# A change to a kernel

A Trainium2 kernel in raw Bass. Each change is traced through the code before it is run; then its result is given, and at the end why.

## The inputs

The reference program's inputs, by name, type and shape:

~~~text
L0_attn_hidden_states: float32 [1, 1024, 256]
L0_attn_Wq: float32 [256, 256]
L0_attn_Wk: float32 [256, 64]
L0_attn_Wv: float32 [256, 64]
L0_attn_Wo: float32 [256, 256]
L0_ffn_gate_w: float32 [60, 256]
L0_ffn_shared_gate_w: float32 [1, 256]
L0_ffn_w13: float32 [60, 352, 256]
L0_ffn_w2: float32 [60, 256, 176]
L0_ffn_se_gate_up_w: float32 [1408, 256]
L0_ffn_se_down_w: float32 [256, 704]
L0_c: float32 [1, 256]
L0_wmod: float32 [256, 1536]
~~~

## The kernel

This version passes the check below. Parts that the changes do not touch are left out, as marked.

~~~python
import concourse.bass as bass
from concourse import mybir
from contextlib import ExitStack
def adaln_layer(nc, x_in, cos_in, sin_in, c_in, wmod_in, wqkv_in, wo_in, wr_in, segu_in, sedn_in,
                w13_in, w2_in, w2any_in, h2rows, ychoice, out):
    f32, bf16, i32, u32 = mybir.dt.float32, mybir.dt.bfloat16, mybir.dt.int32, mybir.dt.uint32
    ALU, ACT, AX = mybir.AluOpType, mybir.ActivationFunctionType, mybir.AxisListType
    S, D = x_in.shape
    P = 128
    NT, NC = S // P, D // P
    HD, NH, NG = 16, 16, 4
    HP = 32
# ... lines 13 to 17 left out
    NE, TOPK = 60, 4
    W1 = w13_in.shape[2]
    I13 = (W1 - D) // NC
    I = I13 // 2
    OWN = 112
    SHARED = I - OWN
    ISH = segu_in.shape[1] // 2
    SHH = ISH // 2
# ... lines 26 to 28 left out
    EPS = 1e-5
# ... lines 30 to 33 left out
    U = 2 * NG
    LEAD = NT + 2
    STEPS = U * NT
    Q_FILL, O_FILL = [4 * NT + 3], []
    fills = 4 * LEAD + 1
    for n in range(STEPS):
        half = 2 * (n + LEAD < STEPS)
# ... lines 41 to 44 left out
        if n % NT == NT - 2 and n < STEPS - 2:
            fills += 1
            Q_FILL.append(fills)
# ... lines 48 to 54 stand in the diff
    with ctx:
        def sb(name, shape, dt=f32):
            return ctx.enter_context(nc.sbuf_tensor(name, shape, dt))
        def ps(name, shape):
            return ctx.enter_context(nc.psum_tensor(name, shape, f32))
        def sem(name):
            return ctx.enter_context(nc.semaphore(name))
        x = sb("x", [P, NT, D])
        xh = sb("xh", [P, NT, D])
# ... lines 64 to 66 left out
        QT = sb("QT", [P, NP, S], bf16)
        QSB = sb("QSB", [P, NT, NH, AR], bf16)
        QTB = sb("QTB", [P, 2, 2, 512], bf16)
        KT = sb("KT", [P, NG, S], bf16)
# ... lines 71 to 77 left out
        MOD = sb("MOD", [P, 2, D])
        modc = sb("modc", [P, 6, NC])
        wide = sb("wide", [P, NC * 6 * D])
        wqkv = sb("wqkv", [P, NC, QKV])
        wo = sb("wo", [P, NC, D])
        wr = sb("wr", [P, NC, NE + 1])
# ... lines 84 to 95 left out
        stats = sb("stats", [P, NT, 6])
        mv = sb("mv", [P, NT, 2])
        veps = sb("veps", [P, NT])
        mhalf = sb("mhalf", [P, NT])
        minus1 = sb("minus1", [P, 16])
        rstd = sb("rstd", [P, NT])
# ... lines 102 to 111 left out
        sgate = sb("sgate", [P, 2, NT])
# ... lines 113 to 120 left out
        QTf = QT[:, :, :].rearrange("p h s -> p (h s)").bitcast(f32)
        rt = [v[:, 0:16 * (NH + NG) * 4].rearrange("p (k t n) -> p k t n", k=4, t=4)
              for v in (QTf, hT[:, :, :].rearrange("p c s -> p (c s)"))]
        small = wqkv[:, :, :].rearrange("p c n -> p (c n)")
        grid = NT * NE
        probs = SC[:, 0:grid].rearrange("p (t e) -> p t e", t=NT)
        slot = SC[:, grid:2 * grid].rearrange("p (t e) -> p t e", t=NT)
        mask = SC[:, :].bitcast(bf16)[:, 4 * grid:5 * grid].rearrange("p (t e) -> p t e", t=NT)
        gt = SC[:, 3 * grid:3 * grid + NE * (NT - 1)].rearrange("p (e k) -> p e k", e=NE)
        gtmp = small[:, 0:2 * D].rearrange("p (k n) -> p k n", k=2)
        wog = wide[:, 0:NC * D].rearrange("p (c n) -> p c n", c=NC)
# ... lines 132 to 139 stand in the diff
        by_row = KT[:, :, :].rearrange("p g s -> p (g s)").rearrange("p (i r) -> p i r", r=P)
        by_block = hTf.bitcast(bf16)[:, 0:NT * TOPK * NB].rearrange("p (i b) -> p i b", b=NB)
        values = qkv[:, :, :].rearrange("p t n -> p (t n)").bitcast(bf16)[:, 0:NT * TOPK * 2 * NB].rearrange("p (i v b) -> p i v b", v=2, b=NB)
# ... lines 143 to 154 left out
        shg = wide[:, 0:ISH]
# ... lines 156 to 159 left out
        EP = [ps(f"EP{p}", [P, 2, 512]) for p in range(2)]
# ... lines 161 to 163 left out
        BANK = [EP[0][:, 0], EP[0][:, 1], EP[1][:, 0], EP[1][:, 1], M2[:, 0], M2[:, 1], PV[:, :], M3[:, :]]
        MR = [BANK[4], BANK[5], BANK[7]]
        ld_x, ld_c, ld_rope, ld_mod = [sem("ld_x0"), sem("ld_x1")], sem("ld_c"), sem("ld_rope"), [sem("ld_mod0"), sem("ld_mod1")]
        ld_qkv, ld_wo, ld_wr, ld_sh = sem("ld_qkv"), sem("ld_wo"), sem("ld_wr"), sem("ld_sh")
        ld_w = [sem(f"ld_w{r}") for r in range(RING // 2)]
        s_eq, s_one, s_lo, s_hi, s_cells, s_read, s_tab = (sem(n) for n in ("s_eq", "s_one", "s_lo", "s_hi", "s_cells", "s_read", "s_tab"))
        h2_st, s_zero, m_next, s_over = sem("h2_st"), sem("s_zero"), sem("m_next"), sem("s_over")
        s_ident, s_const, s_iota, s_pad, s_rstd, s_va, s_ks = (sem(n) for n in ("s_ident", "s_const", "s_iota", "s_pad", "s_rstd", "s_va", "s_ks"))
        s_ec, s_crep, s_mod, s_modev, s_modc, s_mod1 = (sem(n) for n in ("s_ec", "s_crep", "s_mod", "s_modev", "s_modc", "s_mod1"))
        s_var, s_h, s_tr, s_trev = (sem(n) for n in ("s_var", "s_h", "s_tr", "s_trev"))
        s_qkv, s_qkvev, s_rope, s_split, s_qs, s_qa = (sem(n) for n in ("s_qkv", "s_qkvev", "s_rope", "s_split", "s_qs", "s_qa"))
        s_kb, s_qb, s_neg, s_negh, s_div, s_rsum, s_minus1 = (sem(n) for n in ("s_kb", "s_qb", "s_neg", "s_negh", "s_div", "s_rsum", "s_minus1"))
        s_qk, s_qkA, s_turn, s_k1, s_ropes = (sem(n) for n in ("s_qk", "s_qkA", "s_turn", "s_k1", "s_ropes"))
        s_k0 = sem("s_k0")
        m_fill, m_free, a_free, s_negm = sem("m_fill"), sem("m_free"), sem("a_free"), sem("s_negm")
        e_fill, e_done, pv_step = sem("e_fill"), sem("e_done"), sem("pv_step")
        s_at, s_atev, s_wog, s_ao, s_x1 = (sem(n) for n in ("s_at", "s_atev", "s_wog", "s_ao", "s_x1"))
        s_var2, s_h2, s_tr2, s_tr2ev = (sem(n) for n in ("s_var2", "s_h2", "s_tr2", "s_tr2ev"))
        s_lg, s_ld, s_pe, s_mask, s_rank, s_cnt, s_slot = (sem(n) for n in ("s_lg", "s_ld", "s_pe", "s_mask", "s_rank", "s_cnt", "s_slot"))
        s_gate, s_up, s_silu, s_shh, s_shtr, s_shT, s_dn, s_sh = (sem(n) for n in ("s_gate", "s_up", "s_silu", "s_shh", "s_shtr", "s_shT", "s_dn", "s_sh"))
        xg_ld, y_st = [sem(f"xg_ld{b}") for b in range(XBUFS)], [sem(f"y_st{b}") for b in range(BUFS)]
# ... lines 185 to 191 stand in the diff
        QK = [(0, "K", 0, 0), (0, "Q", 0, 0), (0, "Q", 0, 2), (0, "K", 0, 2), (0, "Q", 0, 4), (0, "Q", 0, 6),
              (1, "K", 0, 0), (1, "K", 0, 2), (0, "K", 1, 0), (0, "K", 1, 2), (1, "K", 1, 0), (1, "K", 1, 2),
              (1, "Q", 0, 0), (1, "Q", 0, 2), (1, "Q", 0, 4), (1, "Q", 0, 6)]
# ... lines 195 to 198 left out
        tt1 = slice(NT // 2, NT)
# ... lines 200 to 206 left out
        def rope_parts(h, lo=0, hi=NH + NG):
            tt = slice(4 * h, 4 * h + 4)
# ... lines 209 to 212 left out
        def qk_evac(item, bank):
            h, kind, part, j = item
            dst = QT if kind == "Q" else (KT, KTB)[part]
# ... lines 216 to 218 left out
        def _(sp):
            wm = wmod_in.rearrange("(c p) n -> p c n", p=P)
            for h in range(2):
                sp.dma_start(x[:, 4 * h:4 * h + 4, :],
                             x_in[512 * h:512 * h + 512, :].rearrange("(t p) d -> p t d", p=P)).then_inc(ld_x[h], 16)
                if h == 0:
                    sp.dma_start(ccol[:, 0, :], c_in).then_inc(ld_c, 16)
                    sp.dma_start(wmod[:, :, 0:2 * D], wm[:, :, 0:2 * D]).then_inc(ld_mod[0], 16)
            sp.dma_start(wqkv[:, :, :], wqkv_in.rearrange("(c p) n -> p c n", p=P)).then_inc(ld_qkv, 16)
            sp.dma_start(cosr[:, :, :], cos_in).then_inc(ld_rope, 16)
            sp.dma_start(sinr[:, :, :], sin_in).then_inc(ld_rope, 16)
            sp.dma_start(wmod[:, :, 2 * D:6 * D], wm[:, :, 2 * D:6 * D]).then_inc(ld_mod[1], 16)
            sp.dma_start(wo[:, :, :], wo_in.rearrange("(c p) n -> p c n", p=P)).then_inc(ld_wo, 16)
            sp.dma_start(wr[:, :, :], wr_in.rearrange("(c p) n -> p c n", p=P)).then_inc(ld_wr, 16)
            sp.dma_start(segu[:, :, :], segu_in.rearrange("(c p) n -> p c n", p=P)).then_inc(ld_sh, 16)
            sp.dma_start(sedn[:, 0:NSC - 1, :],
                         sedn_in[0:(NSC - 1) * P, :].rearrange("(c p) n -> p c n", p=P)).then_inc(ld_sh, 16)
            sp.dma_start(sedn[0:SLAST, NSC - 1, :], sedn_in[(NSC - 1) * P:ISH, :]).then_inc(ld_sh, 16)
            def load_pair(e, k):
                sp.dma_start(w13[:, k:k + 2, :], w13_in[bass.ds(e, 2), :, :].rearrange("e p n -> p e n")).then_inc(ld_w[k // 2], 16)
                sp.dma_start(w2[:, k // 2, :], w2_in[bass.ds(e * SHARED, 2 * SHARED), :]).then_inc(ld_w[k // 2], 16)
            for k in range(0, RING, 2):
# ... lines 241 to 247 stand in the diff
                    load_pair(e + 6, (k + 6) % RING)
            def overflow_weights(b, done):
                x = sp.value_load(ovei[0:1, bass.ds(b, 1)], min_val=0, max_val=NE - 1)
                sp.dma_start(w13[:, 0, 0:W1 - D], w13_in[bass.ds(x, 1), :, 0:W1 - D].rearrange("e p n -> p (e n)")).then_inc(done, 16)
                sp.dma_start(w13[0:OWN, 0, W1 - D:W1], w2any_in[bass.ds(x * I, OWN), :]).then_inc(done, 16)
                sp.dma_start(w2[0:SHARED, 0, :], w2any_in[bass.ds(x * I + OWN, SHARED), :]).then_inc(done, 16)
# ... lines 254 to 258 left out
            sp.wait_ge(s_over, 1)
            for e in range(NE - RING, NE - 6):
                expert(e, e % RING)
            sp.wait_ge(m_y, NE - RING + 2)
            overflow_weights(0, ld_w[0])
            nov = sp.value_load(novi[0:1, 0:1], min_val=1, max_val=MAXOV)
            with sp.If(nov > 1):
                with sp.Fori(1, nov) as b:
                    sp.wait_ge(m_yev, b + NE)
                    overflow_weights(b, o_ld)
            for b in range(1, BUFS):
                sp.wait_ge(y_st[b], 16 * (NE // BUFS))
            sp.wait_ge(y_st[0], nov * 16 + 16 * (NE // BUFS))
            for t in range(NT):
                sp.dma_start(YG[t], ychoice[TOPK * P * t:TOPK * P * (t + 1), :].rearrange("(p k) n -> p k n", k=TOPK)).then_inc(s_yg[t], 16)
            for t in range(NT):
                by_pool = sum(p <= t for p in POOL_TILES)
                if t in POOL_TILES:
                    sp.wait_ge(s_finp, by_pool)
                else:
                    sp.wait_ge(s_fin, t + 1 - by_pool)
                sp.dma_start(out[t * P:(t + 1) * P, :], x[:, t, :]).then_inc(out_st, 16)
            sp.wait_ge(out_st, 16 * NT)
        @block.gpsimd
        def _(pool):
# ... lines 284 to 296 left out
            for h in range(2):
                pool.wait_ge(s_const, 3)
                pool.wait_ge(s_var, h + 1)
                pool.tensor_tensor(rstd[:, 4 * h:4 * h + 4], veps[:, 4 * h:4 * h + 4], mhalf[:, 0:4], ALU.pow).then_inc(s_rstd, 1)
# ... lines 301 to 307 left out
            def parts_of_q_in_B(h):
                tt = slice(4 * h, 4 * h + 4)
                pool.tensor_copy(QSB[:, tt, :, 0:HD], q_part(h, 0))
                pool.tensor_tensor(QSB[:, tt, :, HD:BM], residual(h, 0), q_part(h, 2), ALU.subtract).then_inc(s_qb, 1)
            def minus_max(u):
# ... lines 313 to 317 left out
                pool.tensor_tensor(part[:, :, :, BM + 1], negm[:, u % 2], part[:, :, :, BM], ALU.subtract).then_inc(s_negm, 1)
            def divide(u):
# ... lines 320 to 322 left out
                pool.wait_ge(a_free, 2 * u + 3)
# ... lines 324 to 326 left out
                pool.tensor_tensor(AT[:, 4 * qh:4 * qh + 4, 4 * HD * g:4 * HD * (g + 1)].rearrange("p t (j d) -> p t j d", j=4),
                                   o[:, :, :, 0:HD], rsum[:, u % 2].unsqueeze(3).to_broadcast([P, 4, 4, HD]), ALU.mult).then_inc(s_div, 1)
# ... lines 329 to 331 left out
            def then(ins):
                turned[0] += 1
                ins.then_inc(s_turn, 1)
                pool.wait_ge(s_turn, turned[0])
# ... lines 336 to 346 left out
            pool.tensor_tensor(residual(1, NH), residual(1, NH), k_parts(KSA, 1, 0, 1), ALU.subtract).then_inc(s_k1, 1)
# ... lines 348 to 357 left out
            pool.tensor_tensor(q1, q1, q_part(1, 0), ALU.subtract).then_inc(s_qs, 1)
# ... lines 359 to 363 left out
            for h in range(2):
                tt = slice(4 * h, 4 * h + 4)
                pool.tensor_copy(VA[:, tt, :, 0:HD],
                                 qkv[:, tt, (NH + NG) * HD:].rearrange("p t (g d) -> p t g d", g=NG)).then_inc(s_va, 1)
# ... lines 368 to 379 left out
            pool.iota(numbers[:, 0:NB + BUFS - 1].rearrange("p (a b) -> p a b", b=BUFS), pattern=[[0, (NB + BUFS - 1) // BUFS], [P, BUFS]],
                      base=S * TOPK, channel_multiplier=1).then_inc(s_iota, 1)
            pool.wait_ge(s_iota, 5)
            pool.tensor_copy(apart[:, :], numbers[:, 0:NB + BUFS - 1]).then_inc(s_iota, 1)
            for u in range(U - 1):
                minus_max(u + 1)
                divide(u)
            for h in range(2):
# ... lines 388 to 393 stand in the diff
                pool.tensor_tensor(values[:, ch, 0, :], by_block[:, ch, :], iotaf[:, ch].unsqueeze(2).to_broadcast([P, 16, NB]), ALU.mult).then_inc(s_hi, 1)
            def rows_of(e, b, done):
                pool.indirect_dma_start(out=XG[b], out_offset=None, in_=h2rows,
                                        in_offset=bass.IndirectOffsetOnAxis(ap=tab[:, 0, e:e + 1], axis=0),
                                        bounds_check=S - 1, oob_is_err=False).then_inc(done, 16)
# ... lines 399 to 405 stand in the diff
            pool.wait_ge(s_sh, EARLY)
            pool.tensor_tensor(x[:, 0:EARLY, :], x[:, 0:EARLY, :], SH[:, 0:EARLY, :], ALU.add).then_inc(s_base, 1)
# ... lines 408 to 418 left out
            with pool.If(nov > 1):
                with pool.Fori(1, nov) as i:
# ... lines 421 to 424 left out
                    pool.tensor_tensor(spare, late[:, :, 1:n + 1], nil, ALU.add).then_inc(m_next, 1)
                    pool.wait_ge(m_next, i * 2 - 1)
                    pool.tensor_tensor(late[:, :, 0:n], spare, nil, ALU.add).then_inc(m_next, 1)
# ... lines 428 to 433 left out
            pool.wait_ge(s_base, 1)
            for n, t in enumerate(POOL_TILES):
                pool.wait_ge(s_weighted, TOPK * (n + 1))
                for k in range(TOPK):
                    ins = pool.tensor_tensor(x[:, t, :], x[:, t, :], YG[t][:, k, :], ALU.add)
                    if k < TOPK - 1:
                        ins.then_inc(s_acc, 1)
                        pool.wait_ge(s_acc, n * (TOPK - 1) + k + 1)
                ins.then_inc(s_finp, 1)
        @block.scalar
        def _(act):
            act.wait_ge(ld_c, 16)
            nc.scalar.activation(ccol[:, 1, :], ccol[:, 0, :], ACT.Exp, scale=-1.0).then_inc(s_ec, 1)
            def modulated(dst, bank, tp, k):
                for c in range(NC):
                    ins = nc.scalar.activation(dst[:, c, 256 * tp:256 * tp + 256].rearrange("p (t n) -> p t n", t=2),
                                               bank.rearrange("p (t c n) -> p t c n", t=2, c=NC)[:, :, c, :], ACT.Identity,
                                               scale=modc[:, k + 1, c:c + 1], bias=modc[:, k, c:c + 1])
                return ins
            act.wait_ge(s_modc, 1)
            def rows_T1(tp):
                act.wait_ge(s_tr, tp + 1)
                modulated(hT, BANK[3 + tp], tp, 0).then_inc(s_trev, 1)
# ... lines 457 to 460 left out
            for t in range(NT):
# ... lines 462 to 471 left out
                nc.scalar.activation(qkv[:, t, :], BANK[(7 + t) % 8][:, 0:QKV], ACT.Copy).then_inc(s_qkvev, 1)
            def qk(n):
                act.wait_ge(s_qk, n + 1)
                dst, src = qk_evac(QK[n], BANK[n % 4])
                nc.scalar.activation(dst, src, ACT.Copy).then_inc(s_qkA, 1)
# ... lines 477 to 489 left out
            nc.scalar.activation(q_part(1, 0), q1, ACT.Copy).then_inc(s_qs, 1)
# ... lines 491 to 495 left out
            nc.scalar.activation(q_part(1, 2), q1, ACT.Copy).then_inc(s_qs, 1)
# ... lines 497 to 500 left out
            def take_B(u):
                act.wait_ge(m_fill, Q_FILL[u])
                src = MR[(Q_FILL[u] - 1) % 3].bitcast(bf16).rearrange("p (j s) -> p j s", j=2)
                nc.scalar.activation(QTB[0:AR + BR, u % 2], src[0:AR + BR], ACT.Copy).then_inc(a_free, 1)
            def take_output(u):
                act.wait_ge(m_fill, O_FILL[u])
                nc.scalar.activation(OT[:, :], MR[(O_FILL[u] - 1) % 3], ACT.Copy).then_inc(a_free, 1)
            def take_sums(u):
                act.wait_ge(pv_step, NT * (u + 1))
                if u:
                    act.wait_ge(s_div, u)
                nc.scalar.activation(OT[:, :], PV[:, :], ACT.Copy).then_inc(s_atev, 1)
            def attention_T(tp):
                act.wait_ge(s_at, tp + 1)
                for c in range(NC):
                    ins = nc.scalar.activation(hT[:, c, 256 * tp:256 * tp + 256].rearrange("p (t n) -> p t n", t=2),
                                               BANK[AT_BANK[tp]].rearrange("p (t c n) -> p t c n", t=2, c=NC)[:, :, c, :], ACT.Copy)
                ins.then_inc(s_trev, 1)
            def rows_T2(tp):
                act.wait_ge(s_tr2, tp + 1)
                modulated(h2T, BANK[H2_BANK[tp]], tp, 3).then_inc(s_tr2ev, 1)
            def router_exp(h):
                act.wait_ge(s_ld, h + 1)
                tt = slice(4 * h, 4 * h + 4)
                nc.scalar.activation(probs[:, tt, :], probs[:, tt, :], ACT.Exp).then_inc(s_pe, 1)
            take_B(0)
            later_mod(1)
            for n in range(STEPS):
                u, s = divmod(n, NT)
                if s == NT - 1 and n < STEPS - 1:
                    take_B(u + 1)
                if s == 2 and u:
                    take_output(u - 1)
                for p in range(2):
                    act.wait_ge(e_fill, 2 * n + p + 1)
                    if n >= 3 and p == 0:
                        act.wait_ge(pv_step, n - 2)
# ... lines 538 to 558 stand in the diff
                    act.wait_ge(s_dn, t)
                nc.scalar.activation(shT[:, 0:4, :], BANK[4].rearrange("p (c n) -> p c n", c=4), ACT.Copy)
                nc.scalar.activation(shT[:, 4, :], BANK[5][:, 0:P], ACT.Copy)
                nc.scalar.activation(shT[0:SLAST, 5, :], BANK[5][0:SLAST, P:2 * P], ACT.Copy).then_inc(s_shT, 1)
            def shared_silu(t):
                act.wait_ge(s_gate, t + 1)
# ... lines 565 to 573 stand in the diff
                shared_evac(t - 1)
# ... lines 575 to 580 stand in the diff
            def silu(e, b, first=False):
                act.wait_ge(m_gu, e + 1)
                if not first:
                    act.wait_ge(m_h, e - 1)
                nc.scalar.activation(SL[b], BANK[b][:, 0:I], ACT.Silu).then_inc(m_silu, 1)
# ... lines 586 to 594 left out
            with act.If(nov > 1):
                with act.Fori(1, nov) as i:
                    act.wait_ge(m_gu, i + (NE + 1))
                    act.wait_ge(m_h, i + NE)
                    nc.scalar.activation(SL[0], BANK[0][:, 0:I], ACT.Silu).then_inc(m_silu, 1)
            def weighted(t):
                act.wait_ge(s_yg[t], 16)
                for k in range(TOPK):
                    nc.scalar.activation(YG[t][:, k, :], YG[t][:, k, :], ACT.Copy, scale=top[:, t, k:k + 1]).then_inc(s_weighted, 1)
# ... lines 604 to 611 left out
        def _(dve):
            count = [0]
            def then(ins):
                count[0] += 1
                ins.then_inc(dv, 1)
                dve.wait_ge(dv, count[0])
            def statistics(h, var_sem):
                for t in range(4 * h, 4 * h + 4):
                    ins = nc.vector.bn_stats(stats[:, t, :], x[:, t, :])
                then(ins)
                for t in range(4 * h, 4 * h + 4):
# ... lines 623 to 631 stand in the diff
                nc.vector.memset(KSB[:, :, :, AR * i + BM:AR * i + AR], 1.0).then_inc(s_pad, 1)
            dve.wait_ge(s_ec, 1)
            then(nc.vector.tensor_scalar(ccol[:, 2, :], ccol[:, 1, :], 1.0, None, ALU.add))
            then(nc.vector.reciprocal(ccol[:, 2, :], ccol[:, 2, :]))
            then(nc.vector.tensor_tensor(ccol[:, 3, :], ccol[:, 0, :], ccol[:, 2, :], ALU.mult))
            dve.wait_ge(s_const, 1)
            for c in range(NC):
                ins = nc.vector.tensor_scalar(crep[:, c, :], ones[:, :], ccol[:, 3, c:c + 1], None, ALU.mult)
            ins.then_inc(s_crep, 1)
            for h in range(2):
# ... lines 642 to 648 stand in the diff
                    nc.vector.tensor_scalar(modc[:, 1, :], BANK[0][:, NC:2 * NC], 1.0, None, ALU.add).then_inc(s_modc, 1)
            dve.wait_ge(ld_rope, 32)
            dve.wait_ge(s_qkvev, 4)
            a, b, cs, R = rope_parts(0)
            nc.vector.tensor_tensor(R[0], a, cs[0], ALU.mult)
            nc.vector.tensor_tensor(R[1], b, cs[1], ALU.mult)
            nc.vector.tensor_tensor(R[2], a, cs[1], ALU.mult)
            then(nc.vector.tensor_tensor(R[3], b, cs[0], ALU.mult))
# ... lines 657 to 674 left out
            dst, src = qk_evac(QK[0], BANK[0])
            nc.vector.tensor_copy(dst, src).then_inc(s_k0, 1)
# ... lines 677 to 682 left out
            def row_max(k, heads):
# ... lines 684 to 686 left out
                for j in heads:
                    src = take()
                    nc.vector.tensor_reduce(out=mx[:, u % 2, q, j, c:c + 1], in_=src, axis=AX.X, op=ALU.max).then_inc(m_free, 1)
                if k % NT == NT - 1 and heads[0] == 0:
                    minus_max(u)
            def minus_max(u):
                dve.wait_ge(m_free, 4 * NT * (u + 1))
                if u >= 2:
                    dve.wait_ge(s_negm, u - 1)
                nc.vector.tensor_reduce(out=negm[:, u % 2], in_=mx[:, u % 2], axis=AX.X, op=ALU.max, negate=True).then_inc(s_neg, 1)
# ... lines 697 to 703 stand in the diff
            for k in range(LEAD):
                row_max(k, (2, 3))
                if k == NT:
                    ring[0] += 1
                row_max(k, (0, 1))
            for n in range(STEPS):
                k = n + LEAD
                if k < STEPS:
# ... lines 712 to 719 left out
            nc.vector.tensor_scalar(modc[:, 4, :], modc[:, 4, :], 1.0, None, ALU.add).then_inc(s_mod1, 1)
            for k in range(2):
                g0 = gtmp[:, 0, :]
                g1 = gtmp[:, 1, :]
                nc.vector.tensor_scalar(g0, MOD[:, k, :], 0.0, 2.0, ALU.is_ge, ALU.mult)
                then(nc.vector.scalar_tensor_tensor(out=g1, in0=MOD[:, k, :], scalar=-1.0, in1=MOD[:, k, :], op0=ALU.mult, op1=ALU.max))
                then(nc.vector.tensor_scalar(g1, g1, 0.25, None, ALU.max))
                then(nc.vector.scalar_tensor_tensor(out=MOD[:, k, :], in0=g0, scalar=-1.0, in1=g1, op0=ALU.add, op1=ALU.mult))
                if k == 0:
                    dve.wait_ge(ld_wo, 16)
                    nc.vector.tensor_tensor(wog[:, :, :], wo[:, :, :], MOD[:, 0:1, :].to_broadcast([P, NC, D]), ALU.mult).then_inc(s_wog, 1)
            dve.wait_ge(a_free, 2 * U - 1)
            nc.vector.reciprocal(rsum[:, U % 2], OT[:, :].rearrange("p (t j c) -> p t j c", t=4, j=4)[:, :, :, HD]).then_inc(s_rsum, 1)
            def second_norm(h):
                for tp in (2 * h, 2 * h + 1):
# ... lines 735 to 746 stand in the diff
                if t >= 2:
                    dve.wait_ge(s_shtr, t - 1)
                nc.vector.tensor_tensor(shh[t % 2].rearrange("p (a n) -> p a n", a=2), shg.rearrange("p (a n) -> p a n", a=2),
                                        EP[1][:, :, 0:SHH], ALU.mult).then_inc(s_shh, 1)
            def shared_out(t):
# ... lines 752 to 773 stand in the diff
                for t in range(4 * h, 4 * h + 4):
                    ins = nc.vector.max_index(topi[:, t, :], top[:, t, :], probs[:, t, :])
                then(ins)
                then(nc.vector.tensor_copy(topf[:, tt, :], topi[:, tt, :]))
                for t in range(4 * h, 4 * h + 4):
                    ins = nc.vector.tensor_tensor(OH[:, t], iotaf[:, 0:NE].unsqueeze(1).to_broadcast([P, TOPK, NE]),
                                                  topf[:, t, 0:TOPK].unsqueeze(2).to_broadcast([P, TOPK, NE]), ALU.is_equal)
                then(ins)
# ... lines 782 to 793 stand in the diff
            nc.vector.tensor_scalar(thr, iotaf[:, 1:NT], float(P), None, ALU.mult)
            then(nc.vector.tensor_scalar(base, iotaf[:, 0:NE], float(P), None, ALU.mult))
# ... lines 796 to 799 left out
            then(nc.vector.tensor_tensor(gt, cnt.unsqueeze(2).to_broadcast([P, NE, NT - 1]),
                                         thr.unsqueeze(1).to_broadcast([P, NE, NT - 1]), ALU.is_gt))
# ... lines 802 to 810 left out
            def whole(dst, src, n, done, count):
                then(nc.vector.tensor_scalar(dst, src, 0.5 * (1 - n), 1.0 / n, ALU.add, ALU.mult))
                then(nc.vector.tensor_scalar(dst, dst, float(3 * 2 ** 22), None, ALU.add))
                nc.vector.tensor_scalar(dst, dst, -float(3 * 2 ** 22), None, ALU.add).then_inc(done, 1)
                dve.wait_ge(done, count)
            def choices(h):
                tt, ch = slice(4 * h, 4 * h + 4), slice(16 * h, 16 * h + 16)
# ... lines 818 to 821 left out
                nc.vector.tensor_tensor(by_block[:, ch, :], iotaf[:, 0:NB].unsqueeze(1).to_broadcast([P, 16, NB]),
                                        blk[:, ch].unsqueeze(2).to_broadcast([P, 16, NB]), ALU.is_equal).then_inc(s_eq, 1)
                nc.vector.tensor_tensor(by_row[:, ch, :], iotaf[:, :].unsqueeze(1).to_broadcast([P, 16, P]),
                                        row[:, ch].unsqueeze(2).to_broadcast([P, 16, P]), ALU.is_equal).then_inc(s_one, 1)
# ... lines 826 to 874 left out
            def hidden(e1, b, pb):
                dve.wait_ge(m_silu, e1)
                nc.vector.tensor_tensor(HS[pb][:, I * b:I * b + I], SL[b], BANK[b][:, I:2 * I], ALU.mult).then_inc(m_h, 1)
            def result(e, k, sent):
# ... lines 879 to 881 left out
                nc.vector.tensor_tensor(YS[k % BUFS], BANK[6 + k % 2][:, 0:D], MOD[:, 1, :], ALU.mult).then_inc(m_yev, 1)
# ... lines 883 to 914 left out
            def combine(tiles, ends=True):
                for t in tiles:
                    dve.wait_ge(s_yg[t], 16)
                for k in range(TOPK):
                    for t in tiles:
                        ins = nc.vector.scalar_tensor_tensor(out=x[:, t, :], in0=YG[t][:, k, :], scalar=top[:, t, k:k + 1],
                                                             in1=x[:, t, :], op0=ALU.mult, op1=ALU.add)
                        if k == TOPK - 1 and (ends or t < NT - 1):
                            ins.then_inc(s_fin, 1)
# ... lines 924 to 926 left out
            dve.wait_ge(s_base, 1)
# ... lines 928 to 936 left out
            nc.vector.tensor_tensor(x[:, NT - 1, :], x[:, NT - 1, :], SH[:, NT - 1, :], ALU.add).then_inc(s_fin, 1)
        @block.tensor
        def _(pe):
            mm, tr = nc.tensor.matmul, nc.tensor.transpose
            I_ = ident[:, :]
            def transpose_tiles(src, bank, tp):
                for t in range(2):
                    for c in range(NC):
                        o = (t * NC + c) * P
                        ins = tr(bank[:, o:o + P], src[:, 2 * tp + t, c * P:(c + 1) * P], I_)
                return ins
# ... lines 948 to 962 left out
            def rows_T1(tp):
                pe.wait_ge(s_h, tp // 2 + 1)
                transpose_tiles(xh, BANK[3 + tp], tp).then_inc(s_tr, 1)
# ... lines 966 to 990 left out
            def transpose_qk(item, bank, done):
# ... lines 992 to 1005 left out
                ins.then_inc(done, 1)
# ... lines 1007 to 1020 left out
            took = []
            def fill(taker):
                n = len(took)
                took.append(taker)
                if n >= 3:
                    pe.wait_ge(took[n - 3], took[:n - 2].count(took[n - 3]))
                return MR[n % 3]
            def scores_for_max(k, heads):
# ... lines 1029 to 1031 left out
                for j in heads:
                    rows = slice(AR * (j % 2), AR * (j % 2) + AR)
                    mm(fill(m_free), QT[rows, 2 * g + j // 2, q0:q0 + P], KT[rows, g, 512 * c:512 * c + 512], start=True, stop=True).then_inc(m_fill, 1)
            def transpose_B(u):
# ... lines 1036 to 1038 left out
                b = fill(a_free).bitcast(bf16)
# ... lines 1040 to 1043 left out
                        ins = tr(b[0:AR + BR, o:o + P], QSB[:, 4 * qh + t, h:h + 2, :].rearrange("p h c -> p (h c)")[:, 0:AR + BR], identb[:, :])
                ins.then_inc(m_fill, 1)
            def transpose_output(u):
# ... lines 1047 to 1053 stand in the diff
            def scores(n, p):
                u, tt = divmod(n, NT)
                g, qh = q_unit(u)
                if n:
                    pe.wait_ge(e_done, 2 * (n - 1) + p + 1)
                keys, queries = slice(tt * P, (tt + 1) * P), slice(512 * qh, 512 * qh + 512)
# ... lines 1060 to 1066 left out
            def output(n):
                u, tt = divmod(n, NT)
                g, qh = q_unit(u)
                pe.wait_ge(e_done, 2 * n + 2)
                if tt == 0 and u:
                    pe.wait_ge(s_atev, u)
                for j in range(4):
                    ins = mm(PV[HP * j:HP * j + HP, :], VA[:, tt, g, :], PT[n % 3][:, j, :], start=tt == 0, stop=tt == NT - 1)
# ... lines 1075 to 1091 stand in the diff
                first, last = (QK_COUNT[k - 1] if k else 4), QK_COUNT[k]
                scores_for_max(k, (2, 3))
                if k == NT:
# ... lines 1095 to 1097 left out
                if k == LEAD - 1:
                    pe.wait_ge(s_qkA, len(QK) - 1)
                    pe.wait_ge(a_free, 1)
# ... lines 1101 to 1109 left out
            for n in range(STEPS):
                k = n + LEAD
                u = n // NT
                if n:
                    if n % NT == 0:
                        pe.wait_ge(a_free, 2 * u)
                    scores(n, 0)
                    scores(n, 1)
                if k < STEPS:
# ... lines 1119 to 1121 left out
                if n % NT == 1 and n > NT:
                    transpose_output(u - 1)
                if n % NT == NT - 2 and n < STEPS - 2:
# ... lines 1125 to 1153 stand in the diff
                for c in range(NC):
                    o = part * ISH + a * SHH
                    ins = mm(EP[part][:, a, 0:SHH], h2T[:, c, t * P:(t + 1) * P], segu[:, c, o:o + SHH], start=c == 0, stop=c == NC - 1)
                return ins
            def shared_in(t, part, done):
                if t:
# ... lines 1160 to 1177 stand in the diff
                    for s in range(t):
                        mm(BANK[7][:, t * NE:(t + 1) * NE], onesb[:, :], mask[:, s, :], start=s == 0, stop=False)
                    mm(BANK[7][:, t * NE:(t + 1) * NE], upper[:, :], mask[:, t, :], start=t == 0, stop=True)
                for t in range(NT):
                    ins = mm(BANK[6][:, 0:NE], onesb[:, :], mask[:, t, :], start=t == 0, stop=t == NT - 1)
# ... lines 1183 to 1191 left out
            def shared_down(t):
# ... lines 1193 to 1196 left out
                    pe.wait_ge((s_cnt, s_slot)[t], 1)
                for c in range(NSC):
                    w = P if c < NSC - 1 else SLAST
# ... lines 1200 to 1210 stand in the diff
                pe.wait_ge(s_lo, h + 1)
                pe.wait_ge(s_hi, h + 1)
                if h == 0:
                    pe.wait_ge(s_shT, 3)
                for i in range(16 * h, 16 * h + 16):
                    ins = mm(BANK[5][:, 256:256 + 2 * NB], by_row[:, i, :], values[:, i].rearrange("p v b -> p (v b)"),
                             start=i == 0, stop=i == NT * TOPK - 1)
# ... lines 1218 to 1258 left out
            def down_shared(b, s, experts=2):
                for i in range(experts):
                    half = slice(SHARED * i, SHARED * i + SHARED)
                    mm(BANK[6 + i][:, 0:D], HST[b][half, 0:P], w2[half, s, :], start=False, stop=True).then_inc(m_y, 1)
# ... lines 1263 to 1324 left out
def kernel(**inputs):
# ... lines 1326 to 1329 left out
    S, D = a["attn_hidden_states"].shape[1:]
    P, NC = 128, D // 128
    E, I2, _ = a["ffn_w13"].shape
    I = I2 // 2
# ... lines 1334 to 1369 left out
~~~

## The check

Each version is built for the chip and then run in the instruction-level simulator with its race detector on. The run must end, and the outputs must be finite and agree with the reference within bounds. A version can fail by a data race, a semaphore race, a deadlock, NaN or inf, wrong values, a read of memory that it has not written, or a refusal by the build. The simulator fills memory that was never written with NaN and refuses most reads of bytes that still belong to an earlier tile.

## Change 1, to the kernel above

~~~diff
--- before.py
+++ after.py
@@ -48,7 +48,7 @@
         fills += half
     EARLY = NT - 2
     WARM = 14
-    AT_BANK, WO_BANK, H2_BANK = (4, 5, 1, 2), (7, 4, 4, 5), (5, 7, 7, 4)
+    AT_BANK, WO_BANK, H2_BANK, LG_BANK, LAST_BANK = (5, 7, 5, 4), (5, 7, 5, 4), (4, 5, 5, 4), (7, 6), 4
     NB = NE + MAXOV
     POOL_TILES = (2, 3, 5)
     ctx = ExitStack()
@@ -132,8 +132,8 @@
         AT = qkv[:, :, :].rearrange("p t n -> p (t n)")[:, 0:NT * D].rearrange("p (t n) -> p t n", t=NT)
         KTB = xh[:, :, :].rearrange("p t n -> p (t n)").bitcast(bf16).rearrange("p (g s) -> p g s", g=NG)
         QSBf = QSB[:, :, :, :].rearrange("p t h c -> p (t h c)").bitcast(f32)
-        SH = QTf[:, 0:NT * D].rearrange("p (t n) -> p t n", t=NT)
-        OH = QTf[:, 2048:2048 + NT * TOPK * NE].rearrange("p (t k e) -> p t k e", t=NT, k=TOPK)
+        SH = QTf[:, 2048:2048 + NT * D].rearrange("p (t n) -> p t n", t=NT)
+        OH = QTf[:, 0:NT * TOPK * NE].rearrange("p (t k e) -> p t k e", t=NT, k=TOPK)
         PR = QSBf[:, 0:NT * TOPK * NE].rearrange("p (t k e) -> p t k e", t=NT, k=TOPK)
         h2T = QSBf[:, 2048:2048 + NC * S].rearrange("p (c s) -> p c s", c=NC)
         hTf = hT[:, :, :].rearrange("p c s -> p (c s)")
@@ -185,7 +185,7 @@
         m_xt, m_xtev, m_gu, m_silu, m_h, m_ht, m_htev, m_y, m_yev = (sem(f"m_{n}") for n in ("xt", "xtev", "gu", "silu", "h", "ht", "htev", "y", "yev"))
         o_ld = sem("o_ld")
         s_yg = [sem(f"s_yg{t}") for t in range(NT)]
-        s_acc, s_fin, out_st, dv, s_base, s_finp, s_weighted, s_raw = sem("s_acc"), sem("s_fin"), sem("out_st"), sem("dv"), sem("s_base"), sem("s_finp"), sem("s_weighted"), sem("s_raw")
+        s_acc, s_fin, out_st, dv, s_base, s_finp, s_weighted = sem("s_acc"), sem("s_fin"), sem("out_st"), sem("dv"), sem("s_base"), sem("s_finp"), sem("s_weighted")
         block = ctx.enter_context(nc.Block())
         def q_unit(n):
             return n % NG, n // NG
@@ -241,7 +241,7 @@
                 load_pair(k, k)
             for h in range(2):
                 sp.wait_ge(s_h2, h + 1)
-                sp.dma_start(h2rows[512 * h:512 * h + 512, :].rearrange("(t p) d -> p t d", p=P), xh[:, 4 * h:4 * h + 4, :]).then_inc(h2_st, 16)
+                sp.dma_start(h2rows[512 * h:512 * h + 512, :].rearrange("(t p) d -> p t d", p=P), AT[:, 4 * h:4 * h + 4, :]).then_inc(h2_st, 16)
             def expert(e, k):
                 if k % 2 == 0:
                     sp.wait_ge(m_y, e - 2)
@@ -388,6 +388,7 @@
                 tt = slice(4 * h, 4 * h + 4)
                 pool.wait_ge(s_var2, h + 1)
                 pool.tensor_tensor(rstd[:, tt], veps[:, tt], mhalf[:, 0:4], ALU.pow).then_inc(s_rstd, 1)
+            pool.wait_ge(h2_st, 32)
             for h in range(2):
                 ch = slice(16 * h, 16 * h + 16)
                 pool.wait_ge(s_eq, h + 1)
@@ -399,7 +400,6 @@
             def send(e, b):
                 pool.indirect_dma_start(out=ychoice, out_offset=bass.IndirectOffsetOnAxis(ap=tab[:, 1, e:e + 1], axis=0),
                                         in_=YS[b], in_offset=None, bounds_check=S * TOPK - 1, oob_is_err=False).then_inc(y_st[b], 16)
-            pool.wait_ge(h2_st, 32)
             pool.wait_ge(s_tab, 2)
             for e in range(XBUFS):
                 rows_of(e, e, xg_ld[e])
@@ -538,21 +538,15 @@
                     nc.scalar.activation(PT[n % 3][:, 2 * p:2 * p + 2, :], EP[p][:, :, :], ACT.Exp, scale=HD ** -0.5).then_inc(e_done, 1)
                 if s == 0 and u:
                     take_sums(u - 1)
-                if n in (STEPS - 4, STEPS - 3):
-                    attention_T(n - STEPS + 4)
+                if n in (STEPS - 10, STEPS - 9):
+                    attention_T(n - STEPS + 10)
+            act.wait_ge(s_mod1, 1)
+            rows_T2(0)
             take_sums(U - 1)
+            rows_T2(1)
             attention_T(2)
             attention_T(3)
-            act.wait_ge(s_mod1, 1)
-            rows_T2(0)
-            rows_T2(1)
-            act.wait_ge(s_gate, 1)
-            nc.scalar.activation(shg.rearrange("p (a n) -> p a n", a=2), EP[0][:, :, 0:SHH], ACT.Copy).then_inc(s_raw, 1)
             router_exp(0)
-            rows_T2(2)
-            rows_T2(3)
-            router_exp(1)
-            nc.scalar.activation(sgate[:, 0, :], sgate[:, 1, :], ACT.Exp, scale=-1.0).then_inc(s_pe, 1)
             def shared_evac(t):
                 act.wait_ge(s_shtr, t + 1)
                 if t:
@@ -565,9 +559,12 @@
                 if t:
                     act.wait_ge(s_shh, t)
                 nc.scalar.activation(shg.rearrange("p (a n) -> p a n", a=2), EP[0][:, :, 0:SHH], ACT.Silu).then_inc(s_silu, 1)
-            act.wait_ge(s_raw, 1)
-            nc.scalar.activation(shg, shg, ACT.Silu).then_inc(s_silu, 1)
+            shared_silu(0)
+            rows_T2(2)
+            rows_T2(3)
             shared_silu(1)
+            router_exp(1)
+            nc.scalar.activation(sgate[:, 0, :], sgate[:, 1, :], ACT.Exp, scale=-1.0).then_inc(s_pe, 1)
             shared_evac(0)
             for t in range(2, EARLY):
                 shared_silu(t)
@@ -575,6 +572,7 @@
                 if t < 4:
                     ch = slice(16 * (t - 2), 16 * (t - 2) + 16)
                     act.wait_ge(s_iota, 4)
+                    act.wait_ge(h2_st, 32)
                     act.wait_ge(s_eq, t - 1)
                     nc.scalar.activation(values[:, ch, 1, :], by_block[:, ch, :], ACT.Copy, scale=one_up[:, 0:1]).then_inc(s_lo, 1)
             shared_evac(EARLY - 1)
@@ -623,9 +621,9 @@
                     ins = nc.vector.bn_aggr(mv[:, t, :], stats[:, t, :])
                 then(ins)
                 nc.vector.tensor_scalar(veps[:, 4 * h:4 * h + 4], mv[:, 4 * h:4 * h + 4, 1], EPS, None, ALU.add).then_inc(var_sem, 1)
-            def normalise(h, done):
+            def normalise(h, dst, done):
                 for t in range(4 * h, 4 * h + 4):
-                    ins = nc.vector.tensor_scalar(xh[:, t, 0:D], x[:, t, :], mv[:, t, 0:1], rstd[:, t:t + 1], ALU.subtract, ALU.mult)
+                    ins = nc.vector.tensor_scalar(dst[:, t, 0:D], x[:, t, :], mv[:, t, 0:1], rstd[:, t:t + 1], ALU.subtract, ALU.mult)
                 ins.then_inc(done, 1)
             nc.vector.memset(QSB[:, :, :, BR:AR], 0.0).then_inc(s_pad, 1)
             for i in range(2):
@@ -642,7 +640,7 @@
                 dve.wait_ge(ld_x[h], 16)
                 statistics(h, s_var)
                 dve.wait_ge(s_rstd, h + 1)
-                normalise(h, s_h)
+                normalise(h, xh, s_h)
                 if h == 0:
                     dve.wait_ge(s_mod, 1)
                     nc.vector.tensor_copy(modc[:, 0, :], BANK[0][:, 0:NC])
@@ -697,7 +695,7 @@
             def take_output():
                 g, qh = q_unit(U - 1)
                 take()
-                o = BANK[0].rearrange("p (t j c) -> p t j c", t=4, j=4)
+                o = BANK[LAST_BANK].rearrange("p (t j c) -> p t j c", t=4, j=4)
                 then(nc.vector.reciprocal(rsum[:, 0], o[:, :, :, HD]))
                 nc.vector.tensor_tensor(AT[:, 4 * qh:4 * qh + 4, 4 * HD * g:4 * HD * (g + 1)].rearrange("p t (j d) -> p t j d", j=4),
                                         o[:, :, :, 0:HD], rsum[:, 0].unsqueeze(3).to_broadcast([P, 4, 4, HD]), ALU.mult).then_inc(m_free, 1)
@@ -735,12 +733,16 @@
                     dve.wait_ge(s_ao, tp + 1)
                     nc.vector.tensor_tensor(x[:, 2 * tp:2 * tp + 2, :], x[:, 2 * tp:2 * tp + 2, :],
                                             BANK[WO_BANK[tp]].rearrange("p (t n) -> p t n", t=2), ALU.add).then_inc(s_x1, 1)
-                dve.wait_ge(s_x1, 2 * h + 2)
-                statistics(h, s_var2)
-                if h == 0:
-                    take_output()
+                    dve.wait_ge(s_x1, tp + 1)
+                    for t in (2 * tp, 2 * tp + 1):
+                        ins = nc.vector.bn_stats(stats[:, t, :], x[:, t, :])
+                then(ins)
+                for t in range(4 * h, 4 * h + 4):
+                    ins = nc.vector.bn_aggr(mv[:, t, :], stats[:, t, :])
+                then(ins)
+                nc.vector.tensor_scalar(veps[:, 4 * h:4 * h + 4], mv[:, 4 * h:4 * h + 4, 1], EPS, None, ALU.add).then_inc(s_var2, 1)
                 dve.wait_ge(s_rstd, h + 3)
-                normalise(h, s_h2)
+                normalise(h, AT, s_h2)
             def shared_mul(t):
                 dve.wait_ge(s_silu, t + 1)
                 dve.wait_ge(s_up, t + 1)
@@ -752,22 +754,23 @@
                 dve.wait_ge(s_dn, t + 1)
                 nc.vector.scalar_tensor_tensor(out=SH[:, t, :], in0=BANK[6 + t % 2][:, 0:D], scalar=sgate[:, 0, t:t + 1],
                                                in1=MOD[:, 1, :], op0=ALU.mult, op1=ALU.mult).then_inc(s_sh, 1)
-            lg = BANK[6][:, 0:NT * (NE + 1)].rearrange("p (t e) -> p t e", t=NT)
+            lg_of = [BANK[b][:, 0:NT * (NE + 1)].rearrange("p (t e) -> p t e", t=NT) for b in LG_BANK]
             sm = small
             mxl, sml = sm[:, 0:NT], sm[:, NT:2 * NT]
-            def router(h):
+            def probabilities(h):
                 tt = slice(4 * h, 4 * h + 4)
+                lg = lg_of[h]
                 wide4 = lambda v: v[:, tt].unsqueeze(2).to_broadcast([P, 4, NE])
                 dve.wait_ge(s_lg, h + 1)
                 then(nc.vector.reduce_max(mxl[:, tt], lg[:, tt, 0:NE], AX.X))
                 nc.vector.tensor_copy(sgate[:, 1, tt], lg[:, tt, NE])
                 nc.vector.tensor_tensor(probs[:, tt, :], lg[:, tt, 0:NE], wide4(mxl), ALU.subtract).then_inc(s_ld, 1)
-                dve.wait_ge(s_pe, 2 * h + 1)
+                dve.wait_ge(s_pe, h + 1)
                 then(nc.vector.reduce_sum(sml[:, tt], probs[:, tt, :], AX.X))
                 then(nc.vector.reciprocal(sml[:, tt], sml[:, tt]))
                 then(nc.vector.tensor_tensor(probs[:, tt, :], probs[:, tt, :], wide4(sml), ALU.mult))
-                if h:
-                    shared_mul(0)
+            def choose(h):
+                tt = slice(4 * h, 4 * h + 4)
                 for t in range(4 * h, 4 * h + 4):
                     ins = nc.vector.max(top[:, t, :], probs[:, t, :])
                 then(ins)
@@ -782,12 +785,17 @@
                 nc.vector.tensor_reduce(out=mask[:, tt, :], in_=OH[:, tt].rearrange("p t k e -> p t e k"), axis=AX.X, op=ALU.max).then_inc(s_mask, 1)
             dve.wait_ge(s_iota, 6)
             second_norm(0)
+            take_output()
+            probabilities(0)
             second_norm(1)
-            router(0)
-            router(1)
+            shared_mul(0)
+            choose(0)
+            probabilities(1)
+            shared_mul(1)
+            choose(1)
+            dve.wait_ge(s_pe, 3)
             then(nc.vector.tensor_scalar(sgate[:, 1, :], sgate[:, 0, :], 1.0, None, ALU.add))
             then(nc.vector.reciprocal(sgate[:, 0, :], sgate[:, 1, :]))
-            shared_mul(1)
             cnt, nov, inc, off = (sm[:, 64 * (k + 1):64 * (k + 1) + NE] for k in range(4))
             base = sm[:, 4 * P:4 * P + NE]
             thr = sm[:, 400:400 + NT - 1]
@@ -1047,7 +1055,8 @@
                 pe.wait_ge(s_atev, u + 1)
                 b = fill(a_free if u < U - 1 else m_free)
                 if u == U - 1:
-                    b = BANK[0]
+                    b = BANK[LAST_BANK]
+                    pe.wait_ge(s_tr2ev, 1)
                 for t in range(4):
                     ins = tr(b[:, t * P:(t + 1) * P], OT[:, t * P:(t + 1) * P], I_)
                 ins.then_inc(m_fill, 1)
@@ -1075,17 +1084,18 @@
                 ins.then_inc(pv_step, 1)
             def attention_T(tp):
                 transpose_tiles(AT, BANK[AT_BANK[tp]], tp).then_inc(s_at, 1)
-            def project(tp):
+            def project(tp, tiles=(0, 1)):
                 pe.wait_ge(s_wog, 1)
                 pe.wait_ge(s_trev, NT // 2 + tp + 1)
-                for t in range(2):
+                for t in tiles:
                     for c in range(NC):
                         ins = mm(BANK[WO_BANK[tp]][:, t * D:(t + 1) * D], hT[:, c, (2 * tp + t) * P:(2 * tp + t + 1) * P],
                                  wog[:, c, :], start=c == 0, stop=c == NC - 1)
-                ins.then_inc(s_ao, 1)
+                if t == 1:
+                    ins.then_inc(s_ao, 1)
             def rows_T2(tp):
                 pe.wait_ge(s_h2, tp // 2 + 1)
-                transpose_tiles(xh, BANK[H2_BANK[tp]], tp).then_inc(s_tr2, 1)
+                transpose_tiles(AT, BANK[H2_BANK[tp]], tp).then_inc(s_tr2, 1)
             for k in range(LEAD):
                 if k == NT // 2:
                     pe.wait_ge(s_qkA, QK.index((1, "K", 0, 0)))
@@ -1125,29 +1135,27 @@
                     transpose_B(u + 1)
                 if k < STEPS:
                     scores_for_max(k, (0, 1))
-                if n == STEPS - 4:
+                if n == STEPS - 10:
                     pe.wait_ge(m_free, took.count(m_free))
+                    pe.wait_ge(s_div, U // 2)
+                    attention_T(0)
+                if n == STEPS - 9:
                     pe.wait_ge(a_free, took.count(a_free))
-                    pe.wait_ge(s_div, U - 1)
-                if n in (STEPS - 4, STEPS - 3):
-                    attention_T(n - STEPS + 4)
+                    attention_T(1)
+                if n in (STEPS - 8, STEPS - 7):
+                    project(0, (n - STEPS + 8,))
+                if n in (STEPS - 6, STEPS - 5):
+                    project(1, (n - STEPS + 6,))
+                if n == STEPS - 2:
+                    pe.wait_ge(a_free, took.count(a_free))
                 if n in (STEPS - 2, STEPS - 1):
-                    project(n - STEPS + 2)
+                    rows_T2(n - STEPS + 2)
             output(STEPS - 1)
-            transpose_output(U - 1)
-            pe.wait_ge(m_free, took.count(m_free))
-            attention_T(2)
-            attention_T(3)
-            rows_T2(0)
-            rows_T2(1)
-            project(2)
-            pe.wait_ge(s_tr2ev, 1)
-            project(3)
             def logits(tiles):
                 for t in tiles:
                     pe.wait_ge(s_tr2ev, t // 2 + 1)
                     for c in range(NC):
-                        ins = mm(BANK[6][:, t * (NE + 1):(t + 1) * (NE + 1)], h2T[:, c, t * P:(t + 1) * P], wr[:, c, :],
+                        ins = mm(BANK[LG_BANK[t // 4]][:, t * (NE + 1):(t + 1) * (NE + 1)], h2T[:, c, t * P:(t + 1) * P], wr[:, c, :],
                                  start=c == 0, stop=c == NC - 1)
                 return ins
             def shared_half(t, part, a):
@@ -1160,18 +1168,26 @@
                     pe.wait_ge(s_shh if part else s_silu, t)
                 shared_half(t, part, 0)
                 shared_half(t, part, 1).then_inc(done, 1)
+            pe.wait_ge(ld_sh, 48)
+            pe.wait_ge(s_tr2ev, 1)
+            shared_half(0, 0, 0)
+            transpose_output(U - 1)
+            shared_half(0, 0, 1).then_inc(s_gate, 1)
+            pe.wait_ge(s_div, U - 1)
+            pe.wait_ge(m_free, took.count(m_free))
+            pe.wait_ge(s_tr2ev, 2)
+            attention_T(2)
+            attention_T(3)
             pe.wait_ge(ld_wr, 16)
             logits(range(NT // 2)).then_inc(s_lg, 1)
-            pe.wait_ge(ld_sh, 48)
-            shared_half(0, 0, 0)
-            shared_half(0, 0, 1).then_inc(s_gate, 1)
+            project(2)
+            project(3)
+            shared_in(0, 1, s_up)
+            shared_in(1, 0, s_gate)
             rows_T2(2)
             rows_T2(3)
-            shared_in(0, 1, s_up)
+            shared_in(1, 1, s_up)
             logits(range(NT // 2, NT)).then_inc(s_lg, 1)
-            pe.wait_ge(s_raw, 1)
-            shared_half(1, 0, 0)
-            shared_half(1, 0, 1).then_inc(s_gate, 1)
             def ranks():
                 pe.wait_ge(s_mask, 2)
                 for t in range(NT):
@@ -1200,11 +1216,10 @@
                     ins = mm(BANK[6 + t % 2][:, 0:D], shT[0:w, c, :], sedn[0:w, c, :], start=c == 0, stop=c == NSC - 1)
                 ins.then_inc(s_dn, 1)
             shared_T(0)
-            shared_in(1, 1, s_up)
+            shared_in(2, 0, s_gate)
+            shared_in(2, 1, s_up)
             ranks()
-            shared_in(2, 0, s_gate)
             shared_T(1)
-            shared_in(2, 1, s_up)
             shared_down(0)
             def cells(h):
                 pe.wait_ge(s_one, h + 1)
~~~

### Trace

1. The diff, in order.
- AT_BANK, WO_BANK and H2_BANK change; LG_BANK=(7,6) and LAST_BANK=4 are new.
- SH and OH swap places inside QTf.
- s_raw is dropped.
- The h2rows store reads AT instead of xh.
- Pool's `h2_st` wait moves above its `values` writes.
- ACT: attention_T(0/1) moves to steps 54/55, the tail is reordered, the raw copy of shg goes, and `h2_st` is awaited before `values`.
- DVE: normalise takes a destination, take_output reads BANK[4] and moves, bn_stats is split, and router becomes probabilities/choose.
- PE: attention_T, project and rows_T2 move into the step loop; shared_half(0,0,·) moves ahead of attention_T(2); the tail is reordered.

2. Sizes. NH·HD is 256, taken as D, so NC=2, and with NT=8, STEPS=64 and LEAD=10. OH needs 8·4·60=1920 floats in 0:1920. SH needs 2048 in 2048:4096. They are disjoint. Their old neighbours, the queries in QT, are last read in step 63, and DVE first writes OH in choose(0), after s_lg. That closes the swap.

3. Does attention_T(0) at n=54 meet a live bank? Fills before n=54 are 41+4·54+6+6=269. The fill of transpose_B(7) is index 269, and 269%3=2, so it uses BANK[7]. attention_T(0) uses BANK[5], whose last user, index 268, is an m_free taker, and `pe.wait_ge(m_free, took.count(m_free))` covers it. `s_div >= 4` covers units 0 to 3, which are qh=0 and so tiles 0 to 3. At n=55 `pe.wait_ge(a_free, took.count(a_free))` asks for 8+6=14; ACT reaches 14 with take_B(7) at the start of its step 55. BANK[7] is then free, and no cycle appears.

4. project(0) writes BANK[5] at n=56 and 57 after s_trev 5; project(1) writes BANK[7] at 58 and 59 after s_trev 6. Each bank holds two column groups run one after the other, so a start flag clearing the bank's bits cannot break a finished group. The Trainium skill's PSUM page says a start clears bits, not data. s_ao rises only when t==1, giving 1 and 2. transpose_output(6) at n=57 is index 270, BANK[4], read by ACT at step 58, which makes a_free 15.

5. Can rows_T2(0) at n=62 deadlock? It needs s_h2 1, hence s_rstd 3 from Pool after divide(6), hence a_free 15 (ACT step 58) and s_var2 1, hence s_ao 2 (PE n=59). All precede. BANK[4] is covered by the a_free 15 wait, and BANK[5] by s_x1 feeding s_h2. The wait on s_wog at n=56 depends on DVE work whose inputs are partly in left-out lines; nothing printed makes it depend on a later PE step.

6. normalise(0, AT) overwrites AT tiles 0 to 3. Their PE readers signalled s_at, then s_trev, then s_ao, before DVE adds. Pool's divide(6) writes tiles 4 to 7, which are separate. `values` shares qkv with AT; Pool and ACT both wait `h2_st, 32` before writing it, and the PE transposes end before the later select signals. No suspicion remains there.

7. transpose_output(7) writes BANK[4] after `pe.wait_ge(s_tr2ev, 1)`. DVE's take_output overwrites rsum[:,0], last read by Pool divide(6); the fill it awaits comes after s_atev 8, and ACT's take_sums(7) waits s_div 7. AT tiles 4 to 7 are complete before attention_T(2), through s_div 7 and the last m_free. BANK[5] is covered by s_tr2ev 2.

8. logits(0..3) go to BANK[7], whose projection was read before s_h2 1. logits(4..7) go to BANK[6], freed by s_atev 8. s_pe now counts 1, 2, 3 with waits h+1 and 3, matching ACT's three increments in order.

9. The removed block held the shg copy, so shg needs tracing. The kernel has `wog = wide[:, 0:NC * D]` and `shg = wide[:, 0:ISH]`: both start at column 0 of wide. wog is read by every `project`, as the moving operand `wog[:, c, :]`. Formerly ACT's first shg write followed `act.wait_ge(s_gate, 1)`, and PE raised s_gate after project(3), so all readers had finished.

10. What does s_gate 1 say now? The new PE order is:
- shared_half(0,0,0), transpose_output(7), `shared_half(0, 0, 1).then_inc(s_gate, 1)`
- attention_T(2), attention_T(3)
- logits(0..3) with s_lg 1
- project(2), project(3)

The gate increment precedes the last two reads of wog.

11. Does another wait on ACT close it? ACT runs rows_T2(1), attention_T(2), attention_T(3), router_exp(0), then shared_silu(0). attention_T(3) waits s_at 4, raised before project(2). router_exp(0) waits s_ld 1, raised by DVE in probabilities(0) after s_lg 1, also before project(2). In DVE, probabilities(0) precedes second_norm(1), the only place that waits s_ao 3 and 4, so s_ld 1 carries nothing of project(2) or project(3). shared_silu(0) itself waits only `s_gate, t + 1`=1; its `if t:` wait on s_shh is skipped.

12. So the activation `shg ... ACT.Silu` writes wide from column 0 while PE may be reading wog for project(2) or project(3). project(2) waits s_trev 7, which follows ACT's evacuation of tile pair 2; project(3) waits s_trev 8. Those order the projections after ACT's evacuations, not before its Silu. No edge runs from either projection to shared_silu(0). The Trainium overview states that the engines are parallel and order only through semaphores, so queue position on PE gives ACT nothing.

13. The remaining tail: shared_in(1,0) waits s_silu 1, reached without s_ao; shared_mul(0) follows second_norm(1) on DVE; BANK[6]/[7] use in ranks follows s_mask 2. None of them supplies the missing edge, and none stalls.

14. Weighing: the banks, counts and AT reuse close. The unordered pair is ACT's first write of shg against PE's reads of wog in project(2) and project(3), and it is present on every schedule of the semaphores. A race detector should meet it at that point, before any output comparison; the forecast is a data race.

Verdict before the run: it fails with a data race (chance of passing: 5 in 100).

### Result

The version failed with a data race.

~~~text
RaceCondition: Single-core race (core 0)
WRITE(wide) without proper synchronization with prior op READ(wide) which is PE instruction #1365, but this WRITE is only synchronized with PE instructions through #1358.
Prior Instruction I-5210 :  PE Matmult out=[dt.float32@M2_set+256:[[1024, 128], [1, 256]]] in=[dt.float32@wide_set:[[3072, 128], [1, 256]], dt.float32@hT_set+896:[[2048, 128], [1, 128]]] start_tensor_calc=True stop_tensor_calc=False tile_size=(128, 128) tile_position=(0, 0) 
Current Instruction I-1479 : ACT Activation wait:S[s_gate]>=1 out=[dt.float32@wide_set:[[3072, 128], [1, 704]]] in=[dt.float32@EP0_set:[[1024, 128], [512, 2], [1, 352]], 0, 1, 0] func=ActivationFunctionType.Silu  update:S[s_silu]++1
~~~

## Trying a fix

Steps 9 to 12 found it: ACT I-1479, the Silu into `wide`, is ordered through PE #1358 only, while #1365, I-5210, reads `wog` at hT+896, tile 7 in `project(3)`. ACT needs the fourth `s_ao`; a wait before `shared_silu(0)` supplies it and keeps PE's order.

~~~diff
--- before.py
+++ after.py
@@ -560,4 +560,5 @@
                     act.wait_ge(s_shh, t)
                 nc.scalar.activation(shg.rearrange("p (a n) -> p a n", a=2), EP[0][:, :, 0:SHH], ACT.Silu).then_inc(s_silu, 1)
+            act.wait_ge(s_ao, 4)
             shared_silu(0)
             rows_T2(2)
~~~

The fourth `s_ao` comes from the last matmul of `project(3)`, so every read of `wog` precedes the Silu. The new risk is a cycle, but before `project(3)` PE needs from ACT only evacuations through `s_trev` 8, all issued before the wait, and `s_silu` is first awaited later. The remaining risk is a fault in the reordered tail or in left-out aliases that this race hid; the printed counts and banks show none. Chance of passing: 86 in 100.

The patched version passed the check.

The run confirms that the wait for `s_ao` 4 closes the race without a deadlock or a second fault in the simulator; the patched version was not run on a chip. It cures the fault and keeps every line of the change. It gives up the freedom of the first Silu to run beside `project(2)` and `project(3)`. Issuing `shared_half(0, 0, 1)`, with its `s_gate` increment, after `project(3)` is another place to mend.

## Why change 1 failed

The rule, from the Trainium skill's architecture overview, is that a write by one engine over bytes that another reads needs a semaphore edge from the last reader. Before the change `s_gate` 1 gave that edge, because PE raised it after `project(3)` and, by the skill's TensorE page, completes matmuls in program order. A chip is exposed too: a late projection would multiply by Silu values.

The trace in hindsight. Steps 9 to 12 decided it: shared bytes, the early `s_gate`, then the check that `s_at` and `s_ld` carry nothing from either projection. The message's gap, 1365 - 1358 = 7, fits: the reader is the seventh matmul after the last of `logits(range(NT // 2))`, so the covered point is likely its `s_lg` increment, which reaches ACT through `s_ld`.

Step 1 is false in "attention_T, project and rows_T2 move into the step loop": on PE, `attention_T` and `project` of pairs 0 and 1 already stood in the loop and only move to earlier steps, and only `rows_T2(0)` and `rows_T2(1)` move into it.

The recount of steps 3 and 4 holds: 41+216+6+6=269 fills, index 269 in BANK[7], index 270 in BANK[4]. Step 5 left the `s_wog` inputs to omitted lines, and D=256 in step 2 was taken, later matched by the message's 256 columns and `wide` row of 3072. The patched version keeps the bank and AT moves, so in the simulator those pass.

To carry over. When PE work is reordered around a semaphore that another engine takes as leave to overwrite, list every view of the overwritten buffer, here among them `wog` and `shg` on `wide`, and check that each view's last read still comes before the increment, or that another wait, such as the one on `s_ao` here, orders the overwrite after it.
